# A change to a kernel

A Trainium2 kernel in raw Bass. Each change is traced through the code before it is run; then its result is given, and at the end why.

## The inputs

From the reference program:

~~~python
kernel_name = 'mk_adj_resnorm_d1_adj_r2_04494c'
_drawn_inputs = setup_inputs
def setup_inputs(seed: int=0):
    np.random.seed(seed)
    _w = jnp.asarray
    def _rec_inputs():
        import jax
        import jax.numpy as jnp
        _gk = jax.random.key(seed)
        x = -0.001003 + 1 * jax.random.normal(jax.random.fold_in(_gk, 1), (4096, 128), jnp.float32)
        _a = jax.random.bernoulli(jax.random.fold_in(_gk, 2), 0.00390625, (4096, 4096))
        adj = _a.astype(jnp.int32)
        return (x, adj)
    x, adj = _rec_inputs()
    def _L0_gnn_setup():
        import jax, jax.numpy as jnp
        import numpy as np
        IN_FEATURES = 128
        OUT_FEATURES = 128
        N_HEADS = 4
        N_HIDDEN = OUT_FEATURES // N_HEADS
        N_NODES = 3072
        SLOPE = 0.01
        MASK_VAL = -9000000000000000.0
        key = jax.random.key(seed)
        k1, k2, k3, k4 = jax.random.split(key, 4)
        h = jax.random.normal(k1, (N_NODES, IN_FEATURES), dtype=jnp.float32)
        adj_mat = jax.random.randint(k2, (N_NODES, N_NODES), 0, 2, dtype=jnp.int32)
        W = jax.random.normal(k3, (IN_FEATURES, N_HIDDEN * N_HEADS), dtype=jnp.float32) * (1.414 * np.sqrt(2.0 / (IN_FEATURES + N_HIDDEN * N_HEADS)))
        a = jax.random.normal(k4, (N_HEADS, 2 * N_HIDDEN, 1), dtype=jnp.float32) * (1.414 * np.sqrt(2.0 / (2 * N_HIDDEN + 1)))
        return {'h': h, 'adj_mat': adj_mat, 'W': W, 'a': a}
    _L0_gnn_all = _L0_gnn_setup()
    _L0_gnn_in = {k: v for k, v in _L0_gnn_all.items() if k in ('W', 'a')}
    del _L0_gnn_all
    return {'x': x, 'adj': adj, 'L0_gnn_W': _L0_gnn_in['W'], 'L0_gnn_a': _L0_gnn_in['a']}
def setup_inputs(seed=0):
    import zlib
    import numpy as np
    out = dict(_drawn_inputs(seed))
    spreads = {}
    factors = {}
    for name, (base, spread) in spreads.items():
        noise = np.random.default_rng([zlib.crc32(name.encode()), seed]).standard_normal(out[name].shape)
        drawn = base * np.exp(spread * noise) if base else spread * noise
        out[name] = jnp.asarray(drawn.astype(out[name].dtype))
    for name, factor in factors.items():
        out[name] = (out[name] * factor).astype(out[name].dtype)
    return out
~~~

## The kernel

This version passes the check below. Parts that the changes do not touch are left out, as marked.

~~~python
import concourse.bass as bass
from concourse import mybir
from contextlib import ExitStack
def graph_attention_residual_norm(
    nc: bass.Bass,
    x: bass.AP,
    adj: bass.AP,
    W: bass.AP,
    a: bass.AP,
    score_rows: bass.AP,
    out: bass.AP,
):
# ... lines 13 to 16 left out
    u32 = mybir.dt.uint32
    u8 = mybir.dt.uint8
    ALU = mybir.AluOpType
    ACT = mybir.ActivationFunctionType
    AX = mybir.AxisListType
    N, F = x.shape
    H = a.shape[0]
    D = F // H
    K = D + 1
    PARTS = 3
    KP = PARTS * K
    P = 128
    R = 2
    B = N // (P * R)
    T = B * R
    GT = 4
    GB = GT // R
    G = T // GT
    CH = 1024
    NCH = N // CH
    NT = CH // P
    HB = B // 2
    HALF = N // 2
    STEPS = 2 * NT
    GROUPS = H * G
    ALLG = NCH * GROUPS
    ACC = 6
    PER = 2
    BANK = 512
    NB_ACC = NT // PER
    READS = NB_ACC // 2
# ... lines 48 to 70 stand in the diff
        return bool(BY_MATMUL[g % len(BY_MATMUL)])
    def act_stores(k):
        return k < STEPS or k % STEPS in ACT_STORES
    def stores_before(k, by_act):
        return sum(act_stores(i) == by_act for i in range(k))
    act_before = [0]
    dve_before = [0]
    j_groups = [g for g in range(ALLG) if not j_by_matmul(g)]
    j_before = [0]
    for g in range(ALLG):
        act_before.append(act_before[-1] + GT - dve_tiles(g))
        dve_before.append(dve_before[-1] + dve_tiles(g))
        j_before.append(j_before[-1] + (not j_by_matmul(g)))
    def bank_of(s, j):
        return ((s % H) * NB_ACC + j) % ACC
    def reads_before(s, j):
        had = [(s0, j0) for s0 in range(s) for j0 in range(NB_ACC) if bank_of(s0, j0) == bank_of(s, j)]
        return had[-1][0] * READS + had[-1][1] // 2 + 1 if had else None
    ctx = ExitStack()
    with ctx:
        def sb(name, shape, dt):
            return ctx.enter_context(nc.sbuf_tensor(name, shape, dt))
        def pb(name, shape, dt):
            return ctx.enter_context(nc.psum_tensor(name, shape, dt))
        def sem(name):
            return ctx.enter_context(nc.semaphore(name))
        adj_rows = sb("adj_rows", [P, 2, HALF], i32)
        edge_rows = sb("edge_rows", [P, 2, HALF], fp8)
        edges = sb("edges", [P, 2, G, GB * CH * R], u8)
        above = sb("above", [P, CSLOTS, GB * CH * R], u8)
        ij = sb("ij", [P, ISLOTS + JSLOTS, GB * CH * R], u8)
        imat, jmat = ij[:, 0:ISLOTS, :], ij[:, ISLOTS:, :]
        weights = sb("weights", [P, T + 1, H, 2 * KP], bf16)
        srow = sb("srow", [P, 2, CH], fp32)
        heads = sb("heads", [P, NT, H, K], fp32)
        joined = sb("joined", [P, NT, 2, K], fp32)
        y = sb("y", [P, NT, F], fp32)
        rden = sb("rden", [P, NT, H], fp32)
        stats = sb("stats", [P, NT, 6], fp32)
        moments = sb("moments", [P, NT, 2], fp32)
        rstd = sb("rstd", [P, NT], fp32)
        power = sb("power", [P, NT], fp32)
        ident = sb("ident", [P, P], fp32)
        ident16 = sb("ident16", [P, P], bf16)
        ones = sb("ones", [P, P], bf16)
        onesf = sb("onesf", [H, P], fp32)
        wraw = sb("wraw", [P, F], fp32)
        avec = sb("avec", [P, H, 2, D], fp32)
        wprod = sb("wprod", [P, H, 2, D], fp32)
        wa = sb("wa", [P, 2, H], fp32)
        wx = sb("wx", [P, H * K + H], fp32)
        xsum = sb("xsum", [P, XSUMS], fp32)
        t = sb("t", [P, T, H], fp32)
        tneg = sb("tneg", [P, T, H], fp32)
        tbig = sb("tbig", [P, T, H], fp32)
        eA = sb("eA", [P, T, H], fp32)
        eB = sb("eB", [P, T, H], fp32)
        ab = sb("ab", [P, T, H, 2], fp32)
        tmax = sb("tmax", [P, H], fp32)
        tcol = sb("tcol", [H, 1], fp32)
        tdiag = sb("tdiag", [H, H], fp32)
# ... lines 132 to 155 stand in the diff
        def columns(i, j):
            first = (i // R) * CH * R + i % R
            if j is None:
                return slice(first, first + CH * R - R + 1, R)
            return slice(first + j * P * R, first + (j + 1) * P * R - R + 1, R)
        def start_bank(u):
# ... lines 162 to 177 stand in the diff
        wx_ready = sem("wx_ready")
# ... lines 179 to 184 stand in the diff
        a_residual1, a_residual2 = sem("a_residual1"), sem("a_residual2")
        b_product = sem("b_product")
        b_residual1, b_residual2 = sem("b_residual1"), sem("b_residual2")
        b_high = sem("b_high")
        a_middle, b_middle = sem("a_middle"), sem("b_middle")
        a_split, b_split = sem("a_split"), sem("b_split")
        mean_split = sem("mean_split")
        rows_converted = sem("rows_converted")
        words_turned = sem("words_turned")
        stored_act, stored_dve = sem("stored_act"), sem("stored_dve")
        act_above, dve_above = sem("act_above"), sem("dve_above")
        i_ready, j_ready = sem("i_ready"), sem("j_ready")
        group_summed = sem("group_summed")
        sums_read = sem("sums_read")
# ... lines 199 to 212 stand in the diff
        x_tiles = x.rearrange("(b q r) f -> q b (r f)", q=P, r=R)
        x_rows = x.rearrange("(c b q r) f -> c q b r f", c=NCH, q=P, r=R)
        out_rows = out.rearrange("(c b q r) f -> c q b r f", c=NCH, q=P, r=R)
        y_rows = y[:, :, :].rearrange("p (b r) f -> p b r f", r=R)
# ... lines 217 to 230 stand in the diff
                c, h = s // H, s % H
                if s >= 2:
                    sp.wait_ge(act_above, act_before[(s - 1) * G])
# ... lines 234 to 258 stand in the diff
                    sp.wait_ge(y_out, 16 * c)
                    sp.dma_start(y_rows, x_rows[c]).then_inc(y_in, 16)
            sp.wait_ge(y_normed, NCH)
            sp.dma_start(out_rows[NCH - 1], y_rows).then_inc(y_out, 16)
            sp.wait_ge(y_out, 16 * NCH)
        @block.gpsimd
        def _(pool):
            made = [0]
            def link(ins):
                made[0] += 1
                ins.then_inc(pool_chain, 1)
                pool.wait_ge(pool_chain, made[0])
            link(pool.memset(ident[:, :], 0.0))
            pool.affine_select(out=ident[:, :], in_=ident[:, :], compare_op=ALU.not_equal, fill=1.0,
                               base=0, pattern=[[-1, P]], channel_multiplier=1).then_inc(ident_ready, 1)
            pool.wait_ge(ident_ready, 1)
            link(pool.tensor_copy(ident16[:, :], ident[:, :]))
            link(pool.memset(ones[:, :], 1.0))
            link(pool.memset(power[:, :], -0.5))
            link(pool.memset(meanw[:, :, :], 0.0))
# ... lines 279 to 295 stand in the diff
                pool.tensor_tensor(rstd[:, :], rstd[:, :], power[:, :], ALU.pow).then_inc(rstd_ready, 1)
        @block.scalar
        def _(act):
# ... lines 299 to 307 stand in the diff
                         ).then_inc(stored_act, 1)
            for k in range(N // BANK):
                act.wait_ge(start_filled, U_XT + k + 1)
# ... lines 311 to 364 stand in the diff
            def link(ins):
                made[0] += 1
                ins.then_inc(dve_chain, 1)
                dve.wait_ge(dve_chain, made[0])
            def convert(k):
                dve.wait_ge(adj_in[k % 2], 16 * (k // 2 + 1))
                if k >= 2:
                    dve.wait_ge(words_turned, k - 1)
                nc.vector.tensor_scalar(edge_rows[:, k % 2, :], adj_rows[:, k % 2, :], 0.0, EDGE,
                                        ALU.is_gt, ALU.mult, saturate=False).then_inc(rows_converted, 1)
            def store_edges(k):
# ... lines 376 to 383 stand in the diff
                                      ).then_inc(stored_dve, 1)
            dve.wait_ge(w_in, 16)
            dve.wait_ge(a_in, 16)
            w3 = wraw[:, :].rearrange("p (h d) -> p h d", h=H)
            link(nc.vector.tensor_tensor(wprod[:, :, :, :], w3.unsqueeze(2).broadcast_to([P, H, 2, D]),
                                         avec[:, :, :, :], ALU.mult))
            link(nc.vector.tensor_reduce(wa[:, :, :].rearrange("p k h -> p h k"), wprod[:, :, :, :], AX.X, ALU.add))
            by_head = wx[:, 0:H * K].rearrange("p (h k) -> p h k", h=H)
# ... lines 392 to 400 stand in the diff
            nc.vector.memset(h1[:, :, :, D], 1.0)
            dve.wait_ge(consts_ready, 1)
            dve.wait_ge(start_filled, U_MEAN + 1)
            link(nc.vector.tensor_scalar(meanw[0:XSUMS, :, :].rearrange("p h k -> p (h k)"),
                                         start_bank(U_MEAN)[0:XSUMS, 0:H * K], TINY, None,
                                         ALU.mult))
            link(nc.vector.memset(meanw[0:XSUMS, :, D], TINY * (N // XSUMS)))
            dve.wait_ge(start_filled, U_TMAX + 1)
            link(nc.vector.tensor_reduce(tcol[:, :], start_bank(U_TMAX)[0:H, 0:P], AX.X, ALU.max))
            nc.vector.tensor_scalar(tdiag[:, :], ident[0:H, 0:H], tcol[:, :], None,
                                    ALU.mult).then_inc(tdiag_ready, 1)
            dve.sem_inc(start_read_dve, 2)
            nc.vector.tensor_scalar(tneg[:, :, :], t[:, :, :], -1.0, None, ALU.mult)
            nc.vector.tensor_scalar(tbig[:, :, :], t[:, :, :], BIG, None, ALU.mult).then_inc(t_ready, 1)
            both = weights[:, T, :, :].rearrange("p h (z c k) -> p h z c k", z=2, k=K)
            for part in range(PARTS):
                link(nc.vector.tensor_copy(both[:, :, :, part, :], meanw[:, :, :].unsqueeze(2).broadcast_to([P, H, 2, K])))
# ... lines 418 to 424 stand in the diff
            for to in (eA, eB):
# ... lines 426 to 481 stand in the diff
                                               above[:, g % CSLOTS, :].bitcast(u32), I_SHIFT,
                                               edges[:, c % 2, b, :].bitcast(u32), ALU.logical_shift_left,
                                               ALU.bitwise_and).then_inc(i_ready, 1)
            def make_j(g):
                c, b = g // GROUPS, g % G
                n = j_before[g]
                dve.wait_ge(i_ready, g + 1)
                if n >= JSLOTS:
                    dve.wait_ge(group_summed, j_groups[n - JSLOTS] + 1)
                nc.vector.tensor_tensor(jmat[:, n % JSLOTS, :].bitcast(u32), imat[:, g % ISLOTS, :].bitcast(u32),
                                        edges[:, c % 2, b, :].bitcast(u32), ALU.bitwise_xor).then_inc(j_ready, 1)
            def join(s):
                c, h = s // H, s % H
                dve.wait_ge(group_summed, (s + 1) * G)
                for i in range(READS):
                    first = bank_of(s, 2 * i)
                    view = acc[:, first:first + 2, :, :].rearrange("p b j (z c k) -> p (b j) z k c", z=2, k=K)
                    nc.vector.tensor_reduce(joined[:, i * NT // READS:(i + 1) * NT // READS, :, :], view, AX.X,
                                            ALU.add).then_inc(sums_read, 1)
                dve.wait_ge(sums_read, (s + 1) * READS)
                if s == 0:
                    dve.wait_ge(exp_done, 3)
                rows = ab[:, c * NT:(c + 1) * NT, h, :]
                link(nc.vector.tensor_tensor(joined[:, :, :, :], joined[:, :, :, :],
                                             rows.unsqueeze(3).broadcast_to([P, NT, 2, K]), ALU.mult))
                link(nc.vector.tensor_tensor(heads[:, :, h, :], joined[:, :, 0, :], joined[:, :, 1, :], ALU.add))
            def finish(c, part):
                if part == 0:
                    link(nc.vector.reciprocal(rden[:, :, :], heads[:, :, :, D]))
                    link(nc.vector.tensor_tensor(heads[:, :, :, 0:D], heads[:, :, :, 0:D],
                                                 rden[:, :, :].unsqueeze(3).broadcast_to([P, NT, H, D]), ALU.mult))
                    dve.wait_ge(y_in, 16 * (c + 1))
                    y4 = y[:, :, :].rearrange("p j (h d) -> p j h d", h=H)
                    link(nc.vector.tensor_tensor(y4, y4, heads[:, :, :, 0:D], ALU.add))
                    for j in range(NT):
                        last = nc.vector.bn_stats(stats[:, j, :], y[:, j, :])
                    link(last)
                    for j in range(NT):
                        last = nc.vector.bn_aggr(moments[:, j, :], stats[:, j, :])
                    last.then_inc(moments_ready, 1)
                else:
                    dve.wait_ge(rstd_ready, c + 1)
                    for j in range(NT):
                        last = nc.vector.tensor_scalar(y[:, j, :], y[:, j, :], moments[:, j, 0:1], rstd[:, j:j + 1],
                                                       ALU.subtract, ALU.mult)
                    last.then_inc(y_normed, 1)
            compare(0)
            for g in range(ALLG):
                c, gc, b, s = g // GROUPS, g % GROUPS, g % G, g // G
# ... lines 531 to 541 stand in the diff
                    make_j(g)
                if c and gc in FINISH_AT:
                    finish(c - 1, FINISH_AT.index(gc))
            join(NCH * H - 1)
            finish(NCH - 1, 0)
            finish(NCH - 1, 1)
        @block.tensor
        def _(pe):
            def turn_words(k):
                pe.wait_ge(rows_converted, k + 1)
                if k >= 2:
                    was_stored(pe, k - 2)
                for b in range(HB):
                    last = nc.tensor.transpose(tr[k % 2][:, b * P:(b + 1) * P],
                                               edge_rows[:, k % 2, b * P * R:(b + 1) * P * R].bitcast(bf16),
                                               ident16[:, :])
                last.then_inc(words_turned, 1)
            def free_bank(u):
                if u >= ACC:
# ... lines 561 to 568 stand in the diff
                last.then_inc(start_filled, 1)
# ... lines 570 to 578 stand in the diff
                    k = 2 * p + z
# ... lines 580 to 585 stand in the diff
            pe.wait_ge(tmax_ready, 1)
            nc.tensor.transpose(to[0:H, 0:P], tmax[:, :], ident[:, :]).then_inc(start_filled, 1)
# ... lines 588 to 608 stand in the diff
                    pe.wait_ge(a_split, h + 1)
                    pe.wait_ge(b_split, h + 1)
                pe.wait_ge(i_ready, g + 1)
                if not j_by_matmul(g):
                    pe.wait_ge(j_ready, j_before[g + 1])
                for j in range(NT):
                    bank = bank_of(s, j // PER)
                    if b == 0 and j % PER == 0:
                        had = reads_before(s, j // PER)
                        if had:
                            pe.wait_ge(sums_read, had)
                        nc.tensor.matmul(acc[:, bank, :, :], ones[:, :],
                                         weights[:, T, h, :].unsqueeze(1).broadcast_to([P, PER, 2 * KP]),
                                         start=True, stop=False, skip_group_check=True)
                    to = acc[:, bank, j % PER, :]
                    for i in range(GT):
                        k = b * GT + i
                        cols = columns(i, j)
                        i_m = imat[:, g % ISLOTS, cols].bitcast(fp8)
                        if j_by_matmul(g):
                            nc.tensor.matmul(to, i_m, weights[:, k, h, :], start=False, stop=False,
                                             skip_group_check=True)
                            j_m = edges[:, c % 2, b, cols].bitcast(fp8)
                        else:
                            nc.tensor.matmul(to[:, 0:KP], i_m, weights[:, k, h, 0:KP], start=False, stop=False,
                                             skip_group_check=True)
                            j_m = jmat[:, j_before[g] % JSLOTS, cols].bitcast(fp8)
                        last = nc.tensor.matmul(to[:, KP:2 * KP], j_m, weights[:, k, h, KP:2 * KP], start=False,
                                                stop=(b == G - 1 and i == GT - 1), skip_group_check=True)
                last.then_inc(group_summed, 1)
def kernel(x, adj, L0_gnn_W, L0_gnn_a):
# ... lines 640 to 648 left out
    rows, features = arrays["x"].shape
    score_rows = nc.dram_tensor("score_rows", (heads, rows), mybir.dt.float32, kind="Internal").ap()
    out = nc.dram_tensor("out", (rows, features), mybir.dt.float32, kind="ExternalOutput").ap()
    graph_attention_residual_norm(nc, *args, score_rows, out)
    r = run_bass_kernel_spmd(nc, [arrays], core_ids=[0])
    return r.results[0]["out"]
~~~

## The check

Each version is built for the chip and then run in the instruction-level simulator with its race detector on. The run must end, and the outputs must be finite and agree with the reference within bounds. A version can fail by a data race, a semaphore race, a deadlock, NaN or inf, wrong values, a read of memory that it has not written, or a refusal by the build. The simulator fills memory that was never written with NaN and refuses most reads of bytes that still belong to an earlier tile. The race detector takes semaphore waits and drains, with what follows from them, as order. Queue order serves between TensorE's matmuls and transposes, except in the row-tile case below; on another engine it does not order a compute instruction's write after an earlier compute instruction's read, whatever the distance. It also counts as data races, when nothing orders them, two engines on one PSUM bank and 32-partition quadrant, reads included; two matmuls from different row tiles of one tiling mode into one bank and quadrant; and two Pool instructions in which different Q7 cores both read or both write the same 16 partitions, the cores being counted from each operand's start partition. A wait on an engine's compute instruction covers its earlier compute instructions. Most reads of SBUF or PSUM bytes last written under another tensor's name are refused, padding included.

## Change 1, to the kernel above

~~~diff
--- before.py
+++ after.py
@@ -48,23 +48,43 @@
     DVE_TILES = (1, 1, 1, 1, 0)
     BY_MATMUL = (0, 0, 1)
     ACT_STORES = tuple(range(0, STEPS, 2))
-    CONVERT_SPAN = GROUPS - 8
+    CONVERT_FROM, CONVERT_SPAN = 0, GROUPS - 6
+    TURN_LAG = 0
+    CONVERT_FROM_0, CONVERT_SPAN_0 = 10, GROUPS - 10
     DVE_STORE_LAG, ACT_STORE_LAG = 4, 6
     JOIN_AT = 2
     FINISH_AT = (4, 6)
     X_AT = 10
-    S4_AFTER = 8
-    CONVERT_FIRST = 5
+    SROW_AFTER = 6
+    FIRST_CONVERT = (0, 0, 1, 1, 2, 2, 3, 3)
+    FIRST_TURN = (0, 0, 1, 1, 2, 2, 3, 3)
+    FIRST_STORE = (2, 2, 3, 3, 4, 4, 5, 5)
+    SPLIT_AT = (None, 1, 4, 7)
+    SPLIT_DVE_LAG, SPLIT_ACT_LAGS = 2, (5, 7, 8)
     BIG = float(2 ** 60)
     TINY = float(2.0 ** -100)
     EPS = 1e-5
     CSLOTS, ISLOTS, JSLOTS = 4, 3, 3
     EDGE, I_SHIFT = -0.125, 5
     XSUMS = N // BANK
-    CONVERT_AT = [i * CONVERT_SPAN // (STEPS - 1) for i in range(STEPS)]
-    TURN_AT = [at + 1 for at in CONVERT_AT]
-    STORE_AT = [at + (ACT_STORE_LAG if i in ACT_STORES else DVE_STORE_LAG) for i, at in enumerate(CONVERT_AT)]
-    LATE_STORES = {0: (12, 13), 1: (14,), 2: (15,)}
+    HALF_STEPS = NT
+    PROJ_CONVERT = {2: 1, 8: 2, 13: 3}
+    PROJ_TURN = {4: 0, 9: 1, 14: 2}
+    PROJ_STORE = {7: 0, 12: 1}
+    EARLY = HALF_STEPS
+    convert_at, turn_at, store_at = {}, {}, {}
+    for k in range(EARLY, STEPS):
+        i = k - EARLY
+        convert_at.setdefault(FIRST_CONVERT[i], []).append(k)
+        turn_at.setdefault(FIRST_TURN[i], []).append(k)
+        store_at.setdefault(FIRST_STORE[i], []).append(k)
+    for k in range(STEPS, NCH * STEPS):
+        c, i = k // STEPS, k % STEPS
+        start, span = (CONVERT_FROM_0, CONVERT_SPAN_0) if c == 1 else (CONVERT_FROM, CONVERT_SPAN)
+        at = (c - 1) * GROUPS + start + i * span // (STEPS - 1)
+        convert_at.setdefault(at, []).append(k)
+        turn_at.setdefault(at + TURN_LAG, []).append(k)
+        store_at.setdefault(at + (ACT_STORE_LAG if i in ACT_STORES else DVE_STORE_LAG), []).append(k)
     def dve_tiles(g):
         return DVE_TILES[g % len(DVE_TILES)]
     def j_by_matmul(g):
@@ -132,24 +152,22 @@
         tall = sb("tall", [P, H], fp32)
         meanw = sb("meanw", [P, H, K], fp32)
         split = sb("split", [P, T * K], fp32)
-        ij32 = ij[:, :, :].rearrange("p s c -> p (s c)").bitcast(fp32)
+        s_all = sb("s_all", [P, H, T], fp32)
+        s_turned = sb("s_turned", [H * T, P], fp32)
+        early = edges[:, 1, :, :].rearrange("p g c -> p (g c)").bitcast(fp32)
         WIDE = H * K + H
-        features = ij32[:, 0:T * WIDE].rearrange("p (t c) -> p t c", t=T)
+        features = early[:, 0:T * WIDE].rearrange("p (t c) -> p t c", t=T)
         h1 = features[:, :, 0:H * K].rearrange("p t (h k) -> p t h k", h=H)
-        s_rows = features[:, :, H * K:]
-        late_above = above[:, CSLOTS - 3:, :].rearrange("p s c -> p (s c)").bitcast(fp32)[:, 0:2 * T * K].rearrange(
-            "p (z c) -> p z c", z=2)
+        unsplit = [early[:, T * WIDE + i * T * K:T * WIDE + (i + 1) * T * K] for i in range(3)] + [split[:, :]]
+        xq = above[:, :, :].rearrange("p s c -> p (s c)").bitcast(fp32)[:, 0:T * F].rearrange(
+            "p (b r f) -> p b r f", b=B, r=R)
+        xT = ij[:, :, :].rearrange("p s c -> p (s c)").bitcast(fp32)[:, 0:T * F]
         def split_a(h):
-            return late_above[:, h % 2, :].rearrange("p (t k) -> p t k", k=K)
+            return unsplit[h % 2].rearrange("p (t k) -> p t k", k=K)
         def split_b(h):
-            at = (split[:, :], ij32[:, T * WIDE:T * WIDE + T * K])[h % 2]
-            return at.rearrange("p (t k) -> p t k", k=K)
+            return unsplit[2 + h % 2].rearrange("p (t k) -> p t k", k=K)
         def part_of(h, side, part):
             return weights[:, 0:T, h, side * KP + part * K:side * KP + (part + 1) * K]
-        early = edges[:, 1, :, :].rearrange("p g c -> p (g c)").bitcast(fp32)
-        xq = early[:, 0:T * F].rearrange("p (b r f) -> p b r f", b=B, r=R)
-        xT = early[:, T * F:2 * T * F]
-        s4 = early[0:H, 0:N]
         acc_all = pb("acc_all", [P, ACC, PER, BANK // PER], fp32)
         acc = acc_all[:, :, :, 0:2 * KP]
         tr = [pb(f"tr{i}", [P, 2 * BANK], bf16) for i in range(2)]
@@ -162,16 +180,17 @@
             return acc_all[:, u % ACC, :, :].rearrange("p j c -> p (j c)")
         U_XT = 0
         U_PROJ = U_XT + N // BANK
-        U_MEAN = U_PROJ + T // 2
+        U_S = U_PROJ + T // 2
+        U_MEAN = U_S + 1
         U_TMAX = U_MEAN + 1
         U_TALL = U_TMAX + 1
-        U_S4 = U_TALL + 1
-        U_ALL = U_S4 + N // BANK
-        VECTOR_READS = (U_MEAN, U_TMAX, U_TALL)
-        x_in, w_in, a_in, y_in = sem("x_in"), sem("w_in"), sem("a_in"), sem("y_in")
+        U_ALL = U_TALL + 1
+        VECTOR_READS = tuple(range(U_PROJ + 1, U_S, 2)) + (U_MEAN, U_TMAX, U_TALL)
+        x_in = [sem(f"x_in{i}") for i in range(2)]
+        w_in, a_in, y_in = sem("w_in"), sem("a_in"), sem("y_in")
         adj_in = [sem(f"adj_in{i}") for i in range(2)]
         srow_in = [sem(f"srow_in{i}") for i in range(2)]
-        s4_out, y_out = sem("s4_out"), sem("y_out")
+        s_out, y_out = sem("s_out"), sem("y_out")
         ident_ready, consts_ready = sem("ident_ready"), sem("consts_ready")
         pool_chain = sem("pool_chain")
         dve_chain = sem("dve_chain")
@@ -179,6 +198,7 @@
         start_filled = sem("start_filled")
         start_read_act = sem("start_read_act")
         start_read_dve = sem("start_read_dve")
+        s_ready = sem("s_ready")
         tmax_ready, tdiag_ready = sem("tmax_ready"), sem("tdiag_ready")
         t_ready = sem("t_ready")
         exp_in, exp_done = sem("exp_in"), sem("exp_done")
@@ -199,14 +219,19 @@
         rden_ready, added = sem("rden_ready"), sem("added")
         moments_ready, rstd_ready, y_normed = sem("moments_ready"), sem("rstd_ready"), sem("y_normed")
         def store_place(k):
-            c, n, half = k // STEPS, k // 2 % NT, k % 2
+            c, n, half = k // STEPS, k % NT, k // NT % 2
             blocks = edges[:, c % 2, :, :].rearrange("p g (b x) -> p (g b) x", b=GB)
             return blocks[:, half * HB:(half + 1) * HB, n * P * R:(n + 1) * P * R]
         def start_was_read(eng, u):
+            by_dve = sum(v <= u for v in VECTOR_READS)
             if u in VECTOR_READS:
-                eng.wait_ge(start_read_dve, sum(v <= u for v in VECTOR_READS))
+                eng.wait_ge(start_read_dve, by_dve)
             else:
-                eng.wait_ge(start_read_act, u + 1 - sum(v < u for v in VECTOR_READS))
+                eng.wait_ge(start_read_act, u + 1 - by_dve)
+        def heads_are_split(eng):
+            eng.wait_ge(exp_in, 2)
+            eng.wait_ge(a_split, H)
+            eng.wait_ge(b_split, H)
         def was_stored(eng, k):
             eng.wait_ge(stored_act if act_stores(k) else stored_dve, stores_before(k + 1, act_stores(k)))
         block = ctx.enter_context(nc.Block())
@@ -217,14 +242,16 @@
         adj_tiles = adj.rearrange("(b q r) m -> b r q m", q=P, r=R)
         @block.sync
         def _(sp):
-            sp.dma_start(xq.rearrange("p b r f -> p b (r f)"), x_tiles).then_inc(x_in, 16)
+            for i in range(2):
+                sp.dma_start(xq[:, i * HB:(i + 1) * HB, :, :].rearrange("p b r f -> p b (r f)"),
+                             x_tiles[:, i * HB:(i + 1) * HB, :]).then_inc(x_in[i], 16)
             sp.dma_start(wraw[:, :], W).then_inc(w_in, 16)
             sp.dma_start(avec[:, :, :, :].rearrange("p h k d -> p (h k d)"),
                          a.rearrange("h e o -> (h e o)").partition_broadcast(P)).then_inc(a_in, 16)
             def load_adj(k):
                 if k >= 2:
                     sp.wait_ge(rows_converted, k - 1)
-                n, half = k // 2, k % 2
+                n, half = k // STEPS * NT + k % NT, k // NT % 2
                 sp.dma_start(adj_rows[:, k % 2, :],
                              adj_tiles[n // R, n % R, :, half * HALF:(half + 1) * HALF]).then_inc(adj_in[k % 2], 16)
             def load_srow(s):
@@ -234,25 +261,21 @@
                     sp.wait_ge(dve_above, dve_before[(s - 1) * G])
                 sp.dma_start(srow[:, s % 2, :],
                              score_rows[h, c * CH:(c + 1) * CH].partition_broadcast(P)).then_inc(srow_in[s % 2], 16)
-            for k in range(S4_AFTER):
+            for k in range(SROW_AFTER):
                 load_adj(k)
-            start_was_read(sp, U_ALL - 1)
-            sp.dma_start(score_rows, s4).then_inc(s4_out, 16)
-            load_adj(S4_AFTER)
-            sp.wait_ge(s4_out, 16)
+            sp.wait_ge(s_out, 16)
             load_srow(0)
             load_srow(1)
+            for k in range(SROW_AFTER, EARLY + 2):
+                load_adj(k)
             sp.dma_start(y_rows, x_rows[0]).then_inc(y_in, 16)
-            for k in range(S4_AFTER + 1, STEPS + 2):
-                load_adj(k)
             for g in range(ALLG):
                 c, gc, s = g // GROUPS, g % GROUPS, g // G
                 if g % G == 0 and s >= 1 and s + 1 < NCH * H:
                     load_srow(s + 1)
-                for i in range(STEPS):
-                    k = (c + 1) * STEPS + i + 2
-                    if CONVERT_AT[i] == gc and k < NCH * STEPS:
-                        load_adj(k)
+                for k in convert_at.get(g, ()):
+                    if k + 2 < NCH * STEPS:
+                        load_adj(k + 2)
                 if gc == X_AT and c:
                     sp.wait_ge(y_normed, c)
                     sp.dma_start(out_rows[c - 1], y_rows).then_inc(y_out, 16)
@@ -279,17 +302,15 @@
             pool.memset(onesf[:, :], 1.0).then_inc(consts_ready, 1)
             pool.wait_ge(exp_done, 2)
             link(pool.tensor_scalar(eB[:, :, :], eB[:, :, :], -1.0, 0.0, ALU.mult, ALU.add))
-            for pair in range(0, H, 2):
-                for h in (pair, pair + 1):
-                    if h >= 2:
-                        pool.wait_ge(b_split, h - 1)
-                    pool.tensor_tensor(split_b(h), h1[:, :, h, :],
-                                       eB[:, :, h:h + 1].broadcast_to([P, T, K]), ALU.mult).then_inc(b_product, 1)
+            for h in range(H):
+                if h >= 2:
+                    pool.wait_ge(b_split, h - 1)
+                pool.tensor_tensor(split_b(h), h1[:, :, h, :],
+                                   eB[:, :, h:h + 1].broadcast_to([P, T, K]), ALU.mult).then_inc(b_product, 1)
                 for part in range(2):
-                    for h in (pair, pair + 1):
-                        pool.wait_ge((b_high, b_middle)[part], h + 1)
-                        pool.tensor_tensor(split_b(h), split_b(h), part_of(h, 1, part),
-                                           ALU.subtract).then_inc((b_residual1, b_residual2)[part], 1)
+                    pool.wait_ge((b_high, b_middle)[part], h + 1)
+                    pool.tensor_tensor(split_b(h), split_b(h), part_of(h, 1, part),
+                                       ALU.subtract).then_inc((b_residual1, b_residual2)[part], 1)
             for c in range(NCH):
                 pool.wait_ge(moments_ready, c + 1)
                 link(pool.tensor_scalar(rstd[:, :], moments[:, :, 1], 1.0, EPS, ALU.mult, ALU.add))
@@ -299,9 +320,8 @@
             def store_edges(k):
                 act.wait_ge(words_turned, k + 1)
                 c = k // STEPS
-                if k == STEPS + min(ACT_STORES, default=0):
-                    act.wait_ge(start_filled, U_ALL)
-                    act.wait_ge(s4_out, 16)
+                if c == 1:
+                    heads_are_split(act)
                 if c >= 2:
                     act.wait_ge(group_summed, (c - 1) * GROUPS)
                 act.copy(store_place(k).bitcast(fp32), tr[k % 2][:, :].bitcast(fp32).rearrange("p (b n) -> p b n", b=HB)
@@ -311,54 +331,53 @@
                 nc.scalar.activation(xT[:, k * BANK:(k + 1) * BANK], start_bank(U_XT + k), ACT.Identity,
                                      accum_out=xsum[:, k:k + 1]).then_inc(start_read_act, 1)
             for p in range(T // 2):
-                if p % 8 == 0:
-                    store_edges(p // 4)
-                    store_edges(p // 4 + 1)
-                act.wait_ge(start_filled, U_PROJ + p + 1)
-                act.copy(features[:, 2 * p:2 * p + 2, :].rearrange("p t c -> p (t c)"),
-                         start_bank(U_PROJ + p)[:, 0:2 * WIDE]).then_inc(start_read_act, 1)
+                if p % 2 == 0:
+                    act.wait_ge(start_filled, U_PROJ + p + 1)
+                    act.copy(features[:, 2 * p:2 * p + 2, :].rearrange("p t c -> p (t c)"),
+                             start_bank(U_PROJ + p)[:, 0:2 * WIDE]).then_inc(start_read_act, 1)
+                if p in PROJ_STORE:
+                    store_edges(PROJ_STORE[p])
+            act.wait_ge(start_filled, U_S + 1)
+            act.copy(s_turned[:, :], start_bank(U_S)[:, 0:P]).then_inc(start_read_act, 1)
+            start_was_read(act, U_S)
+            act.dma_start(score_rows.rearrange("h (t q) -> (h t) q", q=P), s_turned[:, :]).then_inc(s_out, 16)
+            for k in range(len(PROJ_STORE), 4):
+                store_edges(k)
             act.wait_ge(exp_in, 1)
             nc.scalar.activation(eA[:, :, :], eA[:, :, :], ACT.Exp).then_inc(exp_done, 1)
             nc.scalar.activation(eB[:, :, :], eB[:, :, :], ACT.Exp, scale=0.01).then_inc(exp_done, 1)
-            for k in range(N // BANK):
-                act.wait_ge(start_filled, U_S4 + k + 1)
-                act.copy(s4[:, k * BANK:(k + 1) * BANK], start_bank(U_S4 + k)[0:H, :]).then_inc(start_read_act, 1)
-                if k % 4 == 3:
-                    store_edges(4 + k // 2 - 1)
-                    store_edges(4 + k // 2)
-            early_stores = list(range(8, min(LATE_STORES[0])))
-            for pair in range(0, H, 2):
-                for part in range(PARTS):
-                    for h in (pair, pair + 1):
-                        if part:
-                            act.wait_ge((a_residual1, a_residual2)[part - 1], h + 1)
-                            act.copy(part_of(h, 0, part), split_a(h)).then_inc((a_middle, a_split)[part - 1], 1)
-                        act.wait_ge((b_product, b_residual1, b_residual2)[part], h + 1)
-                        act.copy(part_of(h, 1, part), split_b(h)).then_inc((b_high, b_middle, b_split)[part], 1)
-                    if early_stores and part == 1:
-                        store_edges(early_stores.pop(0))
-                if pair == 0:
-                    act.wait_ge(exp_in, 2)
-                    nc.scalar.activation(ab[:, :, :, :], ab[:, :, :, :], ACT.Exp).then_inc(exp_done, 1)
-            for k in early_stores:
-                store_edges(k)
+            act.wait_ge(exp_in, 2)
+            nc.scalar.activation(ab[:, :, :, :], ab[:, :, :, :], ACT.Exp).then_inc(exp_done, 1)
+            def split_head(h, part):
+                act.wait_ge((b_product, b_residual1, b_residual2)[part], h + 1)
+                act.copy(part_of(h, 1, part), split_b(h)).then_inc((b_high, b_middle, b_split)[part], 1)
+                if part < PARTS - 1:
+                    act.wait_ge((a_residual1, a_residual2)[part], h + 1)
+                    act.copy(part_of(h, 0, part + 1), split_a(h)).then_inc((a_middle, a_split)[part], 1)
+            store_edges(4)
+            split_head(0, 0)
+            store_edges(5)
+            split_head(0, 1)
+            store_edges(6)
+            split_head(0, 2)
+            store_edges(7)
             act.wait_ge(t_ready, 1)
             for g in range(ALLG):
                 c, gc, h, b, s = g // GROUPS, g % GROUPS, g // G % H, g % G, g // G
                 if b == 0:
                     act.wait_ge(srow_in[s % 2], 16 * (s // 2 + 1))
-                if g == 1:
-                    act.wait_ge(a_split, H)
                 if g >= CSLOTS:
                     act.wait_ge(i_ready, g - CSLOTS + 1)
                 for i in range(GT - dve_tiles(g)):
                     nc.scalar.activation(above[:, g % CSLOTS, columns(i, None)], srow[:, s % 2, :], ACT.Sigmoid,
                                          bias=tbig[:, b * GT + i, h:h + 1], scale=BIG).then_inc(act_above, 1)
-                for k in LATE_STORES.get(g, ()):
-                    store_edges(k)
-                for i in range(STEPS if c + 1 < NCH else 0):
-                    if STORE_AT[i] == gc and act_stores(STEPS + i):
-                        store_edges((c + 1) * STEPS + i)
+                for k in store_at.get(g, ()):
+                    if act_stores(k):
+                        store_edges(k)
+                for hs in range(1, H):
+                    for part in range(PARTS):
+                        if g == SPLIT_AT[hs] + SPLIT_ACT_LAGS[part]:
+                            split_head(hs, part)
         @block.vector
         def _(dve):
             made = [0]
@@ -376,8 +395,7 @@
                 dve.wait_ge(words_turned, k + 1)
                 c = k // STEPS
                 if c == 1:
-                    dve.wait_ge(start_filled, U_ALL)
-                    dve.wait_ge(s4_out, 16)
+                    heads_are_split(dve)
                 if c >= 2:
                     dve.wait_ge(group_summed, (c - 1) * GROUPS)
                 nc.vector.tensor_copy(store_place(k).bitcast(u32), tr[k % 2][:, :].bitcast(u32).rearrange("p (b n) -> p b n", b=HB)
@@ -392,9 +410,18 @@
             nc.vector.tensor_copy(by_head[:, :, 0:D], w3)
             nc.vector.tensor_copy(by_head[:, :, D], wa[:, 1, :])
             nc.vector.tensor_copy(wx[:, H * K:], wa[:, 0, :]).then_inc(wx_ready, 1)
-            for k in range(CONVERT_FIRST):
-                convert(k)
-            start_was_read(dve, U_MEAN - 1)
+            convert(0)
+            for p in range(T // 2):
+                if p % 2:
+                    dve.wait_ge(start_filled, U_PROJ + p + 1)
+                    nc.vector.tensor_copy(features[:, 2 * p:2 * p + 2, :].rearrange("p t c -> p (t c)"),
+                                          start_bank(U_PROJ + p)[:, 0:2 * WIDE]).then_inc(start_read_dve, 1)
+                if p in PROJ_CONVERT:
+                    convert(PROJ_CONVERT[p])
+            start_was_read(dve, U_S - 1)
+            start_was_read(dve, U_S - 2)
+            nc.vector.tensor_copy(s_all[:, :, :].rearrange("p h t -> p t h"),
+                                  features[:, :, H * K:]).then_inc(s_ready, 1)
             link(nc.vector.tensor_copy(t[:, :, :], h1[:, :, :, D]))
             nc.vector.tensor_reduce(tmax[:, :], t[:, :, :].rearrange("p t h -> p h t"), AX.X,
                                     ALU.max).then_inc(tmax_ready, 1)
@@ -418,7 +445,6 @@
                 if part < PARTS - 1:
                     link(nc.vector.tensor_tensor(meanw[:, :, :], meanw[:, :, :], both[:, :, 0, part, :], ALU.subtract))
             nc.vector.sem_inc(mean_split, 1)
-            convert(CONVERT_FIRST)
             dve.wait_ge(start_filled, U_TALL + 1)
             nc.vector.tensor_copy(tall[:, :], start_bank(U_TALL)[:, 0:H]).then_inc(start_read_dve, 1)
             dve.wait_ge(start_read_dve, len(VECTOR_READS))
@@ -426,56 +452,52 @@
                 last = nc.vector.tensor_tensor(to[:, :, :], t[:, :, :],
                                                tall[:, :].unsqueeze(1).broadcast_to([P, T, H]), ALU.subtract)
             last.then_inc(exp_in, 1)
+            dve.wait_ge(start_filled, U_S + 1)
+            s_th = s_all[:, :, :].rearrange("p h t -> p t h")
+            link(nc.vector.tensor_tensor(s_th, s_th, tall[:, :].unsqueeze(1).broadcast_to([P, T, H]),
+                                         ALU.add))
+            nc.vector.tensor_scalar(ab[:, :, :, 0], s_th, 0.99, 0.0, ALU.mult, ALU.min)
+            nc.vector.tensor_scalar(ab[:, :, :, 1], s_th, -0.99, 0.0, ALU.mult,
+                                    ALU.min).then_inc(exp_in, 1)
             def compare(g):
                 h, b, s = g // G % H, g % G, g // G
                 n = dve_tiles(g)
                 if n and b < 2:
                     dve.wait_ge(srow_in[s % 2], 16 * (s // 2 + 1))
-                if n and g == 1:
-                    dve.wait_ge(a_split, H)
                 if n and g >= CSLOTS:
                     dve.wait_ge(i_ready, g - CSLOTS + 1)
                 for i in range(GT - n, GT):
                     nc.vector.tensor_scalar(above[:, g % CSLOTS, columns(i, None)], srow[:, s % 2, :],
                                             tneg[:, b * GT + i, h:h + 1], None, ALU.is_ge).then_inc(dve_above, 1)
-            dve.wait_ge(exp_done, 1)
-            todo = list(range(CONVERT_FIRST + 1, STEPS))
-            for pair in range(0, H, 2):
-                for h in (pair, pair + 1):
+            def split_head(h, part):
+                if part == 0:
                     if h >= 2:
                         dve.wait_ge(a_split, h - 1)
                     link(nc.vector.tensor_tensor(split_a(h), h1[:, :, h, :],
                                                  eA[:, :, h:h + 1].broadcast_to([P, T, K]), ALU.mult))
                     link(nc.vector.tensor_copy(part_of(h, 0, 0), split_a(h)))
-                    nc.vector.tensor_tensor(split_a(h), split_a(h), part_of(h, 0, 0),
-                                            ALU.subtract).then_inc(a_residual1, 1)
-                convert(todo.pop(0))
-                convert(todo.pop(0))
-                for h in (pair, pair + 1):
+                else:
                     dve.wait_ge(a_middle, h + 1)
-                    nc.vector.tensor_tensor(split_a(h), split_a(h), part_of(h, 0, 1),
-                                            ALU.subtract).then_inc(a_residual2, 1)
-                convert(todo.pop(0))
-                if pair == 0:
-                    convert(todo.pop(0))
-                    link(nc.vector.tensor_tensor(s_rows, s_rows, tall[:, :].unsqueeze(1).broadcast_to([P, T, H]),
-                                                 ALU.add))
-                    nc.vector.tensor_scalar(ab[:, :, :, 0], s_rows, 0.99, 0.0, ALU.mult, ALU.min)
-                    nc.vector.tensor_scalar(ab[:, :, :, 1], s_rows, -0.99, 0.0, ALU.mult,
-                                            ALU.min).then_inc(exp_in, 1)
-            for k in todo:
-                convert(k)
+                nc.vector.tensor_tensor(split_a(h), split_a(h), part_of(h, 0, part),
+                                        ALU.subtract).then_inc((a_residual1, a_residual2)[part], 1)
+            convert(4)
+            dve.wait_ge(exp_done, 1)
+            split_head(0, 0)
+            convert(5)
+            split_head(0, 1)
+            convert(6)
+            convert(7)
             def make_i(g):
                 c, b = g // GROUPS, g % G
                 dve.wait_ge(act_above, act_before[g + 1])
                 dve.wait_ge(dve_above, dve_before[g + 1])
-                if g % GROUPS == 0:
-                    dve.wait_ge(stored_act, stores_before(STEPS * (c + 1), True))
-                    if c and stores_before(STEPS * (c + 1), False):
-                        dve.wait_ge(stored_dve, stores_before(STEPS * (c + 1), False))
+                if g % GROUPS in (0, G // 2):
+                    steps = STEPS * c + (HALF_STEPS if g % GROUPS == 0 else STEPS)
+                    dve.wait_ge(stored_act, stores_before(steps, True))
+                    if stores_before(steps, False):
+                        dve.wait_ge(stored_dve, stores_before(steps, False))
                 if g == 0:
-                    dve.wait_ge(a_split, H)
-                    dve.wait_ge(b_split, H)
+                    dve.wait_ge(start_filled, U_ALL)
                 if g >= ISLOTS:
                     dve.wait_ge(group_summed, g - ISLOTS + 1)
                 nc.vector.scalar_tensor_tensor(imat[:, g % ISLOTS, :].bitcast(u32),
@@ -531,11 +553,15 @@
                 if g + 1 < ALLG:
                     compare(g + 1)
                 make_i(g)
-                for i in range(STEPS if c + 1 < NCH else 0):
-                    if STORE_AT[i] == gc and not act_stores(STEPS + i):
-                        store_edges((c + 1) * STEPS + i)
-                    if CONVERT_AT[i] == gc:
-                        convert((c + 1) * STEPS + i)
+                for k in store_at.get(g, ()):
+                    if not act_stores(k):
+                        store_edges(k)
+                for k in convert_at.get(g, ()):
+                    convert(k)
+                for hs in range(1, H):
+                    for part in range(PARTS - 1):
+                        if g == SPLIT_AT[hs] + part * SPLIT_DVE_LAG:
+                            split_head(hs, part)
                 if b == JOIN_AT and s:
                     join(s - 1)
                 if not j_by_matmul(g):
@@ -561,8 +587,8 @@
                     start_was_read(pe, u - ACC)
                 return start_bank(u)
             pe.wait_ge(ident_ready, 1)
-            pe.wait_ge(x_in, 16)
             for k in range(N // BANK):
+                pe.wait_ge(x_in[2 * k // (N // BANK)], 16)
                 to = free_bank(U_XT + k)
                 for i in range(GT):
                     last = nc.tensor.transpose(to[:, i * P:(i + 1) * P], xq[:, k * GB + i // R, i % R, :], ident[:, :])
@@ -570,9 +596,8 @@
             pe.wait_ge(wx_ready, 1)
             pe.wait_ge(consts_ready, 1)
             for p in range(T // 2):
-                if p % 8 == 0:
-                    turn_words(p // 4)
-                    turn_words(p // 4 + 1)
+                if p in PROJ_TURN:
+                    turn_words(PROJ_TURN[p])
                 to = free_bank(U_PROJ + p)
                 start_was_read(pe, U_XT + p // 2)
                 for z in range(2):
@@ -580,6 +605,10 @@
                     last = nc.tensor.matmul(to[:, z * WIDE:(z + 1) * WIDE], xT[:, k * P:(k + 1) * P], wx[:, :],
                                             start=True, stop=True)
                 last.then_inc(start_filled, 1)
+            to = free_bank(U_S)
+            pe.wait_ge(s_ready, 1)
+            nc.tensor.transpose(to[:, 0:P], s_all[:, :, :].rearrange("p h t -> p (h t)"),
+                                ident[:, :]).then_inc(start_filled, 1)
             nc.tensor.matmul(free_bank(U_MEAN)[0:XSUMS, 0:H * K], xsum[:, :],
                              wx[:, 0:H * K], start=True, stop=True).then_inc(start_filled, 1)
             to = free_bank(U_TMAX)
@@ -588,21 +617,14 @@
             to = free_bank(U_TALL)
             pe.wait_ge(tdiag_ready, 1)
             nc.tensor.matmul(to[:, 0:H], onesf[:, :], tdiag[:, :], start=True, stop=True).then_inc(start_filled, 1)
-            for k in range(N // BANK):
-                nc.tensor.matmul(free_bank(U_S4 + k)[0:H, :], wa[:, 0, :], xT[:, k * BANK:(k + 1) * BANK],
-                                 start=True, stop=True).then_inc(start_filled, 1)
-                if k % 4 == 3:
-                    turn_words(4 + k // 2 - 1)
-                    turn_words(4 + k // 2)
-            for k in range(8, STEPS):
+            for k in range(len(PROJ_TURN), EARLY):
                 turn_words(k)
             for u in range(U_ALL - ACC, U_ALL):
                 start_was_read(pe, u)
             for g in range(ALLG):
                 c, gc, h, b, s = g // GROUPS, g % GROUPS, g // G % H, g % G, g // G
-                for i in range(STEPS if c + 1 < NCH else 0):
-                    if TURN_AT[i] == gc:
-                        turn_words((c + 1) * STEPS + i)
+                for k in turn_at.get(g, ()):
+                    turn_words(k)
                 if b == 0 and c == 0:
                     if h == 0:
                         pe.wait_ge(mean_split, 1)
~~~

### Trace

1. The diff in order.
- Constants: a lag schedule becomes dicts `convert_at`, `turn_at`, `store_at`. Chunk 1 gets its own start and span, `CONVERT_FROM_0, CONVERT_SPAN_0 = 10, GROUPS - 10`.
- Buffers: `features` and three split buffers move into `edges[:, 1]`, `xq` into `above`, `xT` into `ij`; `s_all` and `s_turned` are new.
- PSUM units: the `U_S4` units go and `U_S` comes; odd projections are read by DVE.
- Semaphores: `x_in` becomes a pair; `s_out` and `s_ready` are new.
- `store_place` and `load_adj`: step k becomes (half, n) instead of (n, half).
- SP: loads are reordered and `load_srow` waits on `s_out`.
- Pool: the split goes head by head.
- ACT: copies even projections, sends the scores, splits heads 1 to 3 inside the group loop.
- DVE: mirrors that; `make_i` waits per half chunk.
- PE: transposes `s_all`; turns follow `turn_at`.

2. Sizes: N=4096, B=16, T=32, GT=4, G=8, NCH=4, NT=8, HB=8, STEPS=16, GROUPS=32, ALLG=128. `early` has 8*4096 bytes = 8192 fp32. `features` takes 32*136 = 4352 and three splits take 3*1056 = 3168, so 7520 fit. `xq` needs 4096 fp32 and `above` has exactly 4*4096/4 = 4096. `xT` needs 4096 of the 6144 in `ij`.

3. Can `xq` or `xT` be overwritten early? `compare(0)` and the sigmoids write `above` after waits on `start_filled` values beyond the XT units. `make_i(0)` writes `ij` after `dve.wait_ge(start_filled, U_ALL)`, past every projection matmul. Both close.

4. Counts of PSUM reads. U_PROJ=8, U_S=24, U_MEAN=25, U_TMAX=26, U_TALL=27, U_ALL=28. `VECTOR_READS` is 9, 11, ..., 23, 25, 26, 27. For u=24, `by_dve` is 8, so ACT must reach 17: 8 XT + 8 even projections + 1. For u=22 it is 23-7=16, and for u=23 DVE must reach 8. All agree with the increments.

5. Scores. DVE writes `s_all` and raises `s_ready`; PE transposes it into the `U_S` bank; ACT copies it, waits its own count through `start_was_read(act, U_S)`, then issues the DMA. SP waits `s_out` 16 before `load_srow`. The in-place add on `s_all` follows `dve.wait_ge(start_filled, U_S + 1)`, which closes the overwrite against the transpose. The transposed rows (h t) by q give column t*128+q, the order `xT` has.

6. Start-up cycle? PE turns 0, 1, 2 come at p=4, 9, 14. Turn 2 needs store 0, on ACT at p=7. `convert(3)` on DVE at p=13 needs `words_turned` 2, raised at p=9. ACT then does store 2, and store 3 needs turn 3, which PE reaches after `U_TALL`, which needs only DVE and bank frees. `exp_done` 1 follows store 3, while DVE has issued `convert(4)` before waiting for it. `load_adj(5)` needs `rows_converted` 4, met by p=13. No cycle.

7. First half of chunk 0: `make_i(0)` needs steps 0..7, all stored by ACT before its group loop. Groups 0..3 read blocks 0..7, which is half 0, so the half-chunk wait matches `store_place`. Steps 8..15: PE at g=1 turns 10, which needs store 8, on ACT at g=2; no `i_ready` wait applies there. PE at g=3 turns 14, needing store 12 on ACT at g=4, where `i_ready` 1 suffices. `make_i(4)` needs 16 stores; the last are on ACT at g=5, which needs `i_ready` 2. It runs.

8. Head splits and stores into `edges[:, 1]`. `heads_are_split` needs `b_split` 4. ACT gives it at g = 7+8 = 15. ACT's first chunk-1 store is k=16 at g = 10+6 = 16, after that. DVE's first is k=17 at 11+4 = 15; ACT's group 15 needs only `i_ready` 12. PE's turn 18 at g=12 waits for ACT's store at g=16, which needs `i_ready` 13; `make_i(12)` needs `group_summed` 10, and PE has 12. This closes.

9. Last trips for chunk 1. `at = (c - 1) * GROUPS + start + i * span // (STEPS - 1)` with c=1, start 10, span 22. i=0: 10. i=7: 10+154//15 = 20. i=13: 10+19 = 29. i=14: 10+20 = 30. i=15: 10+330//15 = 32. So k=31 is converted and turned at g=32, already inside chunk 1's own groups. Is it stored in time?

10. Owner of k=31: `act_stores(k)` asks k < 16 or k % 16 in (0, 2, ..., 14); 31 % 16 = 15, so DVE. Its place is `at + DVE_STORE_LAG` = 32+4 = 36. `store_at[36]` holds 30 (ACT, 30+6) and 31 (DVE).

11. Consumer: `if g % GROUPS in (0, G // 2):` is true at g=32 and g=36. At g=32, steps = 16+8 = 24: k=22 is stored by ACT at 24 and k=23 by DVE at 24, so it is met. At g=36, steps = 16+16 = 32, and the lines are `dve.wait_ge(stored_act, stores_before(steps, True))` and `dve.wait_ge(stored_dve, stores_before(steps, False))`. The latter asks for 8: k = 17, 19, ..., 31.

12. Which of those has DVE issued by then? Lags put 29 at g=33 and 27 at 26+4 = 30, so 7 are done. The loop body reads `make_i(g)`, then `for k in store_at.get(g, ()):` with `store_edges(k)`. At g=36 DVE therefore waits inside `make_i(36)` for `stored_dve` 8, while the only instruction raising it to 8 is `store_edges(31)`, after `make_i(36)` on the same DVE stream. ACT never increments `stored_dve`: its loop filters on `act_stores(k)`.

13. Could ACT's half save it? Store 30 sits on ACT at g=36 after sigmoids needing `i_ready` 33, so `stored_act` is reached; it does not affect the DVE count. A wait blocks the stream it stands in, and each engine has one instruction stream with its own program counter, as the Trainium skill's architecture overview says.

14. Other chunks: c=2, 3 use start 0 and span 26, so i=15 falls at 32*(c-1)+26 and its store at +30, before the half boundary. Only chunk 1 breaks.

15. Weighing: the early phases order their accesses by the lines named, and no earlier race was found. DVE waits for its own later store at g=36 on every schedule; PE then starves of `i_ready`, ACT of slots. The forecast is a deadlock.

Verdict before the run: it deadlocks (chance of passing: 3 in 100).

### Result

The version deadlocked.

~~~text
DeadlockException: Deadlock detected!
simulate(): machine quiescent with 35 timeline(s) still parked — deadlock:
  core 0 I-145: parked on SemWait { wait: SyncWait { sync_type: semaphore, id: 136, ant_name: Some("rows_converted"), wait_mode: sem_ge_imm, wait_value: Some(36), wait_reg: None }, receive_overhead_ns: 0 }
  core 0 I-1609: parked on SemWait { wait: SyncWait { sync_type: semaphore, id: 139, ant_name: Some("stored_dve"), wait_mode: sem_ge_imm, wait_value: Some(8), wait_reg: None }, receive_overhead_ns: 11 }
  core 0 I-286: parked on SemWait { wait: SyncWait { sync_type: semaphore, id: 148, ant_name: Some("moments_ready"), wait_mode: sem_ge_imm, wait_value: Some(1), wait_reg: None }, receive_overhead_ns: 35 }
[cut]
~~~

## Trying a fix

Step 12 found it: I-1609, `stored_dve` 8, is `make_i(36)` ahead of `store_edges(31)`. `rows_converted` 36 (`load_adj(37)`) and `moments_ready` 1 follow from DVE's stop. The list is cut. A span of 21 puts store 31 at group 35; later chunks' last stores already fit.

~~~diff
--- before.py
+++ after.py
@@ -51,5 +51,5 @@
     CONVERT_FROM, CONVERT_SPAN = 0, GROUPS - 6
     TURN_LAG = 0
-    CONVERT_FROM_0, CONVERT_SPAN_0 = 10, GROUPS - 10
+    CONVERT_FROM_0, CONVERT_SPAN_0 = 10, GROUPS - 11
     DVE_STORE_LAG, ACT_STORE_LAG = 4, 6
     JOIN_AT = 2
~~~

Step 31 is converted and turned at g=31 and stored at 35, before `make_i(36)`. Store 17 stays at 15, store 16 at 16, behind the head splits. Tightest turns: 23 at g=19 awaits DVE's store at 21, which needs `group_summed` 19; 33 at g=33 awaits store 31 at 35, which needs 33. Both counts are met. The remaining risk is a race the deadlock hid. Chance of passing: 85 in 100.

The patched version passed the check.

The run confirms that storing step 31 at group 35 cures the cycle and that the hidden race that was feared did not appear; the patched version was not run on a chip. "I-1609, `stored_dve` 8, is `make_i(36)`" is not settled: PE's `turn_words(33)` waits for the same count. One group of chunk 1's conversion span is given up. `CONVERT_FROM_0 = 9` with the span left at 22 would also give 35, but it would put store 16 at group 15. There ACT's `heads_are_split(act)` waits for `b_split` 4 ahead of its own `split_head(3, 2)`, which raises it, so by the code that version would deadlock as well; it was not run.

## Why change 1 failed

A wait cannot be met by an increment that stands behind it in the same stream; the architecture page's one stream per engine makes that hold on a chip too (not run). Before the change chunk 1's last DVE store fell at 24 + 4 = 28, its last ACT store at 22 + 6 = 28, and `make_i` waited for the whole chunk at group 32.

The trace in hindsight. Steps 9 to 12 decided it. Step 15 is false in "PE then starves of `i_ready`": PE parks earlier, at g=33, in `turn_words(33)`, since 32 + 26//15 = 33 and `was_stored(pe, 31)` needs step 31's store; `i_ready` ends at 36 and group 33 needs only 34. That stall would also hold `make_i(36)`, which needs `group_summed` 34 while PE has given 33. The patched version's pass bears out the start-up of steps 6 to 8 and shows no second fault.

To carry over. When a static schedule is rescaled, compute the last item's slot for each chunk and compare it with the first wait that needs it, including whether the wait precedes the producing call in the same engine's loop body and whether another engine waits for it earlier.
